# A change to a kernel

A Trainium2 kernel in raw Bass. Each change is traced through the code before it is run; then its result is given, and at the end why.

## The inputs

From the reference program:

~~~python
kernel_name = 'mk_adaln_ffn_d1_seqx_r2_412dc3'
~~~

The reference program's inputs, by name, type and shape:

~~~text
x: float32 [32, 128, 512]
itok_B_0_63: int32 [32]
L0_cond_W: float32 [64, 512, 512]
L0_cond_b: float32 [64, 512]
L0_ffn_w_gate: float32 [1536, 512]
L0_ffn_w_up: float32 [1536, 512]
L0_ffn_w_down: float32 [512, 1536]
~~~

## The kernel

This version passes the check below. Parts that the changes do not touch are left out, as marked.

~~~python
from contextlib import ExitStack
import concourse.bass as bass
from concourse import mybir
B, S, H = 32, 128, 512
CATS = 64
INNER = 1536
BLOCK = 32
P = 128
CHUNK = 512
CHUNKS = B * S // CHUNK
BPC = CHUNK // S
KH = H // P
NT = INNER // P
ROW = NT * CHUNK
PIECE_TILES = 3
PIECE = PIECE_TILES * CHUNK
Q = NT // PIECE_TILES
PIECES = Q * CHUNKS
WCOLS = INNER * H // P
WBLOCKS = WCOLS // BLOCK
TILE_BLOCKS = 512 // BLOCK
SLICES = 3
WSLICES = WCOLS // 512
# ... lines 24 to 26 left out
RING = 4
SPILLED = 19
KEPT = PIECES - SPILLED
AHEAD = 6
PASS2 = {5: (0, 0, 3, 4), 6: (4, 4, 4, 4), 7: (4, 4, 1, 0)}
MSLOTS = 4
# ... lines 33 to 38 stand in the diff
EVEN_AT, ODD_AT = 21, 22
WARM = 11
ACT_QMAX = 32767.0
W_QMAX = 7.0
# ... lines 43 to 46 left out
def adaln_ffn(nc, x, cats, cond_w, cond_b, w_gate, w_up, w_down, out):
# ... lines 48 to 50 left out
    gate_dram = nc.dram_tensor("gate_scratch", (PIECES, P, PIECE), f32, kind="Internal").ap()
    up_dram = nc.dram_tensor("up_scratch", (PIECES, P, PIECE), f32, kind="Internal").ap()
    prod_dram = nc.dram_tensor("product_scratch", (SPILLED, P, PIECE), f32, kind="Internal").ap()
    ctx = ExitStack()
    with ctx:
        arena = ctx.enter_context(nc.sbuf_tensor("arena", [P, 207 * 1024], mybir.dt.uint8))
        base = nc.sbuf_base - 207 * 1024
        def place(name, offset, shape, dt):
            return nc.alloc_sbuf_tensor_at(name, [P] + shape, dt, offset=base + offset)
        K = 1024
        wt_gate = place("wt_gate", 0, [2, KH, INNER], f16)
        prod_ring = place("prod_ring", 0, [RING, PIECE], f32)
        prod_kept = place("prod_kept", 24 * K, [KEPT - 2 * RING, PIECE], f32)
        cond_head = place("cond_head", 24 * K, [CHUNKS - 1, KH, CHUNK], f32)
        xq_head = place("xq_head", 24 * K, [CHUNKS - 1, KH, 2, CHUNK], f16)
        bias_rows = place("bias_rows", 80 * K, [H], f32)
# ... lines 67 to 72 left out
        code = place("code", 80 * K, [2, PIECE], i16)
        sigq = place("sigq", 86 * K, [PIECE], u16)
        cmag = place("cmag", 89 * K, [2, PIECE], i16)
        act_codes = place("act_codes", 0, [PIECES, PIECE], i16)
        wt_up = place("wt_up", 96 * K, [2, KH, INNER], f16)
        wt_down = place("wt_down", 120 * K, [2, NT, H], f16)
        w_ring = place("w_ring", 96 * K, [BPC, KH, H], f32)
        x_ring = place("x_ring", 128 * K, [BPC, H], f32)
        xt = place("xt", 136 * K, [2, KH, S], f32)
        R = 144 * K
        wf = place("wf", R, [WSLICES, 512], f32)
        wparts = place("wparts", R + 24 * K, [WSLICES, 2, 512], f16)
        stage = place("stage", R + 36 * K, [2, PIECE_TILES, CHUNK], f32)
        gate_ring = place("gate_ring", R, [RING, PIECE], f32)
        sig = place("sig", R + 24 * K, [2, PIECE], f32)
        back_ring = place("back_ring", R, [AHEAD, PIECE], f32)
        cond_last = place("cond_last", R + 48 * K, [1, KH, CHUNK], f32)
        xq_last = place("xq_last", R + 48 * K, [1, KH, 2, CHUNK], f16)
        up_ring = place("up_ring", R, [AHEAD, PIECE], f32)
        up_extra = place("up_extra", R + 48 * K, [1, PIECE], f32)
        umag = place("umag", 96 * K, [MSLOTS, PIECE], i16)
        junk = place("junk", 108 * K, [2, PIECE], bf16)
        o_even = place("o_even", 96 * K, [Q, 2, PIECE_TILES, CHUNK], f16)
        o_odd_head = place("o_odd_head", R + 44 * K, [Q // 2, 2, PIECE_TILES, CHUNK], f16)
        o_odd_tail = place("o_odd_tail", 0, [Q // 2, 2, PIECE_TILES, CHUNK], f16)
        gate_odd = place("gate_odd", R, [PIECE], f32)
        ocode = place("ocode", R + 6 * K, [2, PIECE], i16)
        sgn = place("sgn", R + 12 * K, [2, PIECE], i16)
# ... lines 101 to 106 stand in the diff
        ident32 = place("ident32", C + 4608, [P], f32)
        ident16 = place("ident16", C + 5120, [P], f16)
        bias = place("bias", C + 5376, [B, KH], f32)
        cat_f = place("cat_f", C + 5888, [B], f32)
        cat_row = place("cat_row", C + 6016, [B], i32)
# ... lines 112 to 118 left out
        cat_id = place("cat_id", C + 7008, [B], i32)
        assert C + 7136 <= 207 * K
        def cond_chunk_at(i):
            last = isinstance(i, int) and i == CHUNKS - 1
            return cond_last[:, 0:1, :, :] if last else cond_head[:, bass.ds(i, 1), :, :]
        def xq_at(i, part):
            last = isinstance(i, int) and i == CHUNKS - 1
            return xq_last[:, 0:1, :, part, :] if last else xq_head[:, bass.ds(i, 1), :, part, :]
# ... lines 127 to 153 left out
        def o_slot(h, q):
            if h == 0:
                return o_even[:, q, :, :, :]
            return o_odd_head[:, q, :, :, :] if q < Q // 2 else o_odd_tail[:, q - Q // 2, :, :, :]
# ... lines 158 to 163 left out
        def due(count, at, of):
            return -(-(at + 1) * count // of) + -at * count // of
# ... lines 166 to 169 left out
        psum = [ctx.enter_context(nc.psum_tensor(f"bank{n}", [P, CHUNK], f32)) for n in range(6)]
        wt_bank = ctx.enter_context(nc.psum_tensor("wt_bank", [P, 2, KH, P], f16))
        bias_bank = ctx.enter_context(nc.psum_tensor("bias_bank", [P, 512], f32))
        def up_bank(i, n):
            if isinstance(i, int) and i == 2 * CHUNKS - 1 and n >= BANKS:
# ... lines 175 to 179 left out
        def down_bank(h, r):
            if h == 0:
                return psum[r][:, :]
            if r < 2:
                return psum[BPC + r][:, :]
            if r == 2:
                return wt_bank[:, :, :, :].rearrange("p h k n -> p (h k n)").bitcast(f32)
            return bias_bank[:, :]
        TURN_BANKS = (wt_bank, bias_bank, psum[5], psum[4], psum[3], psum[2])
        def turn_bank(n):
            bank = TURN_BANKS[n if n < len(TURN_BANKS) else n % 2]
            if bank is wt_bank:
                return wt_bank[:, :, :, :]
            return bank[:, :].bitcast(f16).rearrange("p (h k n) -> p h k n", h=2, k=KH)
        def sem(name):
            return ctx.enter_context(nc.semaphore(name))
        idx_in, bias_in, wgate_in, wup_in = sem("idx_in"), sem("bias_in"), sem("wgate_in"), sem("wup_in")
        w_in = [sem(f"w_in{n}") for n in range(BPC)]
        w_head_in = [sem(f"w_head_in{n}") for n in range(HALVED)]
        halves_copied = sem("halves_copied")
        x_in = [sem(f"x_in{n}") for n in range(BPC)]
        ident_made, kx_made, spare_made = sem("ident_made"), sem("kx_made"), sem("spare_made")
        onehot_made, bias_summed, bias_ready = sem("onehot_made"), sem("bias_summed"), sem("bias_ready")
        x_turned, x_copied = sem("x_turned"), sem("x_copied")
# ... lines 204 to 208 left out
        wt_ready = [sem(f"wt_ready{n}") for n in range(SLICES)]
# ... lines 210 to 227 left out
        up_again_in = [sem(f"up_again_in{n}") for n in range(2)]
        gate_again_in = [sem(f"gate_again_in{n}") for n in range(2)]
        sgn_made, signed_made = sem("sgn_made"), sem("signed_made")
        ucode_made, prod_used = sem("ucode_made"), sem("prod_used")
# ... lines 232 to 237 stand in the diff
        third_high, third_ready = sem("third_high"), sem("third_ready")
        head_signs, head_codes = sem("head_signs"), sem("head_codes")
        part_max, all_max = sem("part_max"), sem("all_max")
        scalar_step, scale_ready = sem("scalar_step"), sem("scale_ready")
        pm = [scalar_column() for _ in range(8)]
        am = [scalar_column() for _ in range(8)]
        (WG, COND, WU, WD, GATE, ACTV, UP, PROD) = range(8)
# ... lines 245 to 249 left out
        c_o, s_o, k_o, k_y = (scalar_column() for _ in range(4))
# ... lines 251 to 253 left out
        x_flat = x
        wg_view = w_gate.rearrange("(n p) h -> p n h", p=P)
        wu_view = w_up.rearrange("(n p) h -> p n h", p=P)
        wd_view = w_down.rearrange("(m p) i -> p m i", p=P)
        wf_down = wf[:, :, :].rearrange("p (m j) c -> p m (j c)", m=KH)
        def piece_rows(dram, n):
            return dram[bass.ds(n, 1), :, :].rearrange("a p n -> (a p) n")
        def held(eng, value):
            if not isinstance(value, int):
# ... lines 263 to 266 left out
        def _(sp):
            def load_x_batch(i, r, first):
                b = BPC * i + r
                if not first:
                    turned = held(sp, b - BPC + 1)
                    sp.wait_ge(idx_in, 16)
                    sp.wait_ge(x_turned, turned)
                sp.dma_start(x_ring[:, r, :],
                             x_flat[bass.ds(b, 1), :, :].rearrange("a s d -> (a s) d")).then_inc(x_in[r], 16)
            def load_w_batch(i, r, first):
                b = BPC * i + r
                cat = sp.value_load(cat_id[0:1, bass.ds(b, 1)], min_val=0, max_val=CATS - 1)
                sp.wait_ge(idx_in, 16)
# ... lines 280 to 287 left out
            sp.dma_start(cat_id[0:1, :], cats.rearrange("(a n) -> a n", a=1)).then_inc(idx_in, 16)
            for r in range(2):
                load_x_batch(0, r, True)
            sp.wait_ge(idx_in, 16)
            for r in range(BPC):
# ... lines 293 to 309 stand in the diff
                sp.wait_ge(idx_in, 16)
                sp.wait_ge(wdown_maxed, m + 1)
                sp.dma_start(wd_tile[:, :], wd_view[:, bass.ds(m, 1), :].rearrange("p a i -> p (a i)"))\
                    .then_inc(wdown_tile_in, 16)
            sp.wait_ge(w_low, 2 * WSLICES)
            for m in range(KH):
                sp.dma_start(wf_down[:, m, :], wd_view[:, m, :]).then_inc(wdown_in[m], 16)
            def load_gate(j):
                n = gate_piece(j)
                sp.wait_ge(stage_out[n % Q % 2], stored(n, 0))
# ... lines 320 to 323 left out
            sp.wait_ge(w_low, 3 * WSLICES)
# ... lines 325 to 338 left out
            def load_up(p):
# ... lines 340 to 344 left out
                else:
                    sp.wait_ge(tile_done, 2 * NT * CHUNKS)
                sp.wait_ge(stage_out[n % Q % 2], stored(n, 1))
# ... lines 348 to 353 left out
            def load_x(b, r):
                sp.dma_start(x_res[:, r % 2, :], x_flat[bass.ds(b, 1), :, :].rearrange("a s d -> (a s) d"))\
# ... lines 356 to 358 left out
            for q, at in ((0, EVEN_AT), (1, ODD_AT)):
                sp.wait_ge(umag_made, max_of(at) + 1)
                load_gate_again(q, q)
                load_up(LOADED - 2 + q)
            sp.wait_ge(tile_copied, 2 * NT * CHUNKS)
# ... lines 364 to 371 left out
            for n in range(Q + 1):
                sp.wait_ge(umag_made, PIECES - 1 if n == 0 else PIECES)
                sp.wait_ge(ucode_made, n + 1)
                sp.wait_ge(sgn_made, n + 1)
                load_again(n + 2, n)
            for n in range(Q + 1, 2 * Q + 1):
                sp.wait_ge(ucode_made, n + 1)
# ... lines 379 to 385 stand in the diff
                        sp.wait_ge(ucode_made, used)
                        sp.wait_ge(sgn_made, used)
                        load_again(Q * i + 2 * Q + r + 3, r + 1)
                    made = held(sp, BPC * i + r + 1)
                    sp.wait_ge(idx_in, 16)
# ... lines 391 to 405 stand in the diff
                pool.wait_ge(part_max, which + 1)
                nc.gpsimd.partition_all_reduce(am[which], pm[which], P, RMAX).then_inc(all_max, 1)
            for which in range(PROD + 1):
                over_partitions(which)
        @block.scalar
        def _(act):
            act.dma_start(cat_row[0:CATS, :], cats.rearrange("(a n) -> a n", a=1).to_broadcast([CATS, B]))\
                .then_inc(bias_in, 16)
            act.dma_start(bias_rows[0:CATS, :], cond_b).then_inc(bias_in, 16)
# ... lines 415 to 421 left out
            def high_part(w, n, slot, used):
                act.wait_ge(w_stepped, WSLICES * w + n + 1)
                if used:
                    act.wait_ge(wt_ready[slot], used)
                nc.scalar.activation(wparts[:, bass.ds(slot, 1), 0, :].rearrange("p a c -> p (a c)"),
                                     wf[:, bass.ds(n, 1), :].rearrange("p a c -> p (a c)"),
                                     ACT.Copy, scale=w_mul[w]).then_inc(w_high, 1)
            def copy_wt(n):
                act.wait_ge(w_turned, n + 1)
                nc.scalar.activation(wt_gate[:, :, :, n * P:(n + 1) * P], turn_bank(n), ACT.Copy).then_inc(w_copied, 1)
            def turn_wt(w, it, j):
                n = WSLICES * w + SLICES * it + j
# ... lines 434 to 440 left out
            def cond_chunk(i, first, weights=None):
                for r in range(BPC):
                    copy_xt(i, r, first)
                    if weights == 1 and r == 1:
                        act.wait_ge(wscale_ready, 1)
                    if weights is not None and r >= weights:
                        high_part(0, BPC * (i - 4) + r - 1, BPC * (i - 4) + r - 1, 0)
# ... lines 448 to 465 left out
            def copy_tile(i, n, first, dram, side):
                q, t = n // PIECE_TILES, NT * i + n
                done = 16 * (Q // 2) * i + 16 * (q // 2)
                if n % PIECE_TILES == 0 and (not first or q >= 2):
                    act.wait_ge(stage_out[q % 2], done)
                    act.wait_ge(piece_maxed, Q * i + q - 1)
# ... lines 472 to 540 left out
            def up_magnitude(k):
# ... lines 542 to 549 left out
                if LOADED <= k < LOADED + 2:
                    if k == LOADED:
                        act.wait_ge(tile_copied, 2 * NT * CHUNKS)
# ... lines 553 to 559 left out
            def first_up_codes(cols, signs, codes):
                nc.scalar.activation(sgn[:, 0, cols], gate_again(0)[:, cols], ACT.Sign).then_inc(signs, 1)
                nc.scalar.activation(ocode[:, 0, cols], up_again(0)[:, cols], ACT.Copy, scale=k_u).then_inc(codes, 1)
            def up_codes(i, first):
                for q in range(1 if first else 0, Q):
                    act.wait_ge(gate_again_in[q % 2], 32 * i + (16 if q < 2 else 32))
                    if not first or q >= 2:
                        act.wait_ge(signed_made, Q * i + q - 1)
                    nc.scalar.activation(sgn[:, q % 2, :], gate_again(q), ACT.Sign).then_inc(sgn_made, 1)
                    if not first or q >= 2:
                        act.wait_ge(up_again_in[q % 2], 32 * i + (0 if q < 2 else 16))
                    if not first or q >= 2:
                        act.wait_ge(o_ready, Q * i + q - 1)
# ... lines 573 to 583 left out
            first_up_codes(TAIL, sgn_made, ucode_made)
            act.wait_ge(umag_made, PIECES)
            up_codes(0, True)
            with act.Fori(1, CHUNKS) as i:
                up_codes(i, False)
        @block.tensor
        def _(pe):
            def spare_matmuls(count):
# ... lines 592 to 598 stand in the diff
                pe.wait_ge(x_in[r], 16 * i + 16)
                if not first or r >= 2:
                    pe.wait_ge(x_copied, b - 1)
                by_part = x_ring[:, r, :].rearrange("s (p k) -> s k p", k=KH)
                for k in range(KH):
                    mm = nc.tensor.transpose(psum[4 + r % 2][:, k * S:(k + 1) * S], by_part[:, k, :], ident32[:, :])
                mm.then_inc(x_turned, 1)
            def cond_matmul(i, r, first, last=False, between=None):
# ... lines 607 to 611 left out
                if last:
                    pe.wait_ge(cond_copied, B - BPC + 1)
                for m in range(KH):
                    bank = psum[0] if last and m < KH // 2 else psum[r]
                    for k in range(KH):
                        mm = nc.tensor.matmul(bank[:, m * S:(m + 1) * S], w_ring[:, r, k, m * P:(m + 1) * P],
                                              xt[:, r % 2, k, :], start=(k == 0), stop=(k == KH - 1))
                    if last and m == KH // 2 - 1:
                        mm.then_inc(last_half_done, 1)
                    if between and m == KH // 2 - 1:
                        between()
                mm.then_inc(cond_done, 1)
            def cond_halves(r, between):
                pe.wait_ge(x_copied, r + 1)
                for ks in (range(KH // 2), range(KH // 2, KH)):
                    if ks.start and between:
                        between()
                    pe.wait_ge(w_in[r] if ks.start else w_head_in[r], 16)
# ... lines 630 to 637 stand in the diff
                mm.then_inc(cond_done, 1)
            def turn_w(n):
                pe.wait_ge(w_low, n + 1)
                if n >= len(TURN_BANKS):
                    pe.wait_ge(w_copied, n - 5 if n < len(TURN_BANKS) + 2 else n - 1)
                elif TURN_BANKS[n] is psum[3]:
                    pe.wait_ge(cond_copied, B)
                elif TURN_BANKS[n] is psum[2]:
                    pe.wait_ge(cond_copied, B - 1)
                elif TURN_BANKS[n] is psum[4] or TURN_BANKS[n] is psum[5]:
                    pe.wait_ge(x_copied, B)
                for h in range(2):
                    for k in range(KH):
                        mm = nc.tensor.transpose(turn_bank(n)[:, h, k, :], wparts[:, n, h, k * P:(k + 1) * P], ident16[:, :])
                mm.then_inc(w_turned, 1)
            def sum_bias_and_turn():
                pe.wait_ge(onehot_made, 1)
                for m in range(KH):
                    mm = nc.tensor.matmul(bias_bank[:, m * B:(m + 1) * B], bias_rows[0:CATS, m * P:(m + 1) * P],
                                          onehot[0:CATS, :], start=True, stop=True)
# ... lines 658 to 664 stand in the diff
                cond_matmul(0, 3, True, False, lambda: turn_x(1, 0, False))
            def cond_chunk(i, first, last):
                for r in range(BPC):
                    if r < BPC - 1:
                        turn_x(i, r + 1, first)
                    elif not last:
# ... lines 671 to 677 stand in the diff
                cond_chunk(i, False, False)
            cond_chunk(CHUNKS - 1, False, True)
            def tile_matmul(i, c, n, wt, first):
                t = NT * i + n
                bank = up_bank(i, n)
                if isinstance(i, int) and i == 2 * CHUNKS - 1 and n >= BANKS:
# ... lines 684 to 687 left out
                for k in range(KH):
                    if first and n == 0:
                        pe.wait_ge(xq_ready, k + 1)
                    w_hi, w_lo = (wt[:, h, k, n * P:(n + 1) * P] for h in range(2))
                    x_hi, x_lo = (xq_at(c, h)[:, :, k, :].rearrange("p a s -> p (a s)") for h in range(2))
                    nc.tensor.matmul(bank, w_hi, x_hi, start=(k == 0), stop=False)
                    nc.tensor.matmul(bank, w_hi, x_lo, start=False, stop=False)
                    mm = nc.tensor.matmul(bank, w_lo, x_hi, start=False, stop=(k == KH - 1))
                mm.then_inc(tile_done, 1)
            def gate_chunk(i):
                first = isinstance(i, int) and i == 0
                if not first:
                    pe.wait_ge(xq_ready, KH + i)
                for n in range(NT):
# ... lines 702 to 704 left out
                    if first and n < WSLICES - TURNED:
# ... lines 706 to 720 left out
            def down_tile(h, q, r, t):
                k, bank = PIECE_TILES * q + t, down_bank(h, r)
                o_hi, o_lo = (o_slot(h, q)[:, part, t, r * P:(r + 1) * P] for part in range(2))
                nc.tensor.matmul(bank, o_hi, wt_down[:, 0, k, :], start=(k == 0), stop=False)
                nc.tensor.matmul(bank, o_hi, wt_down[:, 1, k, :], start=False, stop=False)
                return nc.tensor.matmul(bank, o_lo, wt_down[:, 0, k, :], start=False, stop=(k == NT - 1))
            def piece_by_thirds(q):
                for t in range(PIECE_TILES):
                    last = t == PIECE_TILES - 1
                    k, count = PIECE_TILES * q + t, q + 1 if last else (PIECE_TILES - 1) * q + t + 1
                    pe.wait_ge(ohigh_made if last else third_high, count)
                    for r in range(BPC):
                        o_hi = o_slot(0, q)[:, 0, t, r * P:(r + 1) * P]
                        for part in range(2):
                            nc.tensor.matmul(down_bank(0, r), o_hi, wt_down[:, part, k, :],
                                             start=(k == 0 and part == 0), stop=False)
                    pe.wait_ge(o_ready if last else third_ready, count)
                    for r in range(BPC):
                        o_lo = o_slot(0, q)[:, 1, t, r * P:(r + 1) * P]
                        mm = nc.tensor.matmul(down_bank(0, r), o_lo, wt_down[:, 0, k, :], start=False, stop=False)
                mm.then_inc(piece_used, 1)
            def down_quarter(i, h, q, first):
                pe.wait_ge(o_ready, Q * i + q + 1)
                for r in range(BPC):
                    if q == 0 and not first:
                        pe.wait_ge(y_made, BPC * (i - 2) + r + 1)
                    for t in range(PIECE_TILES):
                        mm = down_tile(h, q, r, t)
                    if q == Q - 1:
# ... lines 750 to 755 stand in the diff
            pe.wait_ge(max_used, PIECES - 1)
            for n in range(WARM):
                nc.tensor.matmul(down_bank(1, 1), wt_down[:, 0, n, 0:P], wt_down[:, 0, n, :], start=True, stop=True)
            for h in range(2):
                for q in range(Q):
                    if h == 0 and q < 2:
# ... lines 762 to 771 stand in the diff
            def link(ins):
                steps[0] += 1
                ins.then_inc(scalar_step, 1)
                dve.wait_ge(scalar_step, steps[0])
# ... lines 776 to 779 left out
            for n in (1, 2, 4, 8, 16):
                link(V.tensor_scalar(ramp[:, n:2 * n], ramp[:, 0:n], float(n), None, ALU.add))
            link(V.transpose(ramp_turned[:, :], ramp[:, :]))
            for g in range(P // 32):
                mine = slice(32 * g, 32 * g + 32)
                done = V.tensor_scalar(ident32[mine, mine], ramp[mine, :], ramp_turned[mine, 0:1], None, ALU.is_equal)
                if g < P // 32 - 1:
# ... lines 787 to 789 left out
            for g in range(CATS // 32):
                mine = slice(32 * g, 32 * g + 32)
                link(V.tensor_scalar(part_f[mine, :], ramp_turned[mine, 0:1], 32.0 * g, None, ALU.add))
            V.tensor_copy(ident16[:, :], ident32[:, :]).then_inc(ident_made, 1)
            dve.wait_ge(bias_in, 32)
# ... lines 795 to 797 left out
            def weight_steps(w, which):
                link(V.tensor_scalar(wstep[:, w, :], wstep[:, w, :], 1.0 / W_QMAX, TINY, ALU.mult, ALU.max))
                link(V.reciprocal(wrecip[:, w, :], wstep[:, w, :]))
                V.tensor_reduce(pm[which], wstep[:, w, :], AX.X, ALU.max).then_inc(part_max, 1)
            def weight_scale(w, which):
                dve.wait_ge(all_max, which + 1)
                mul_i, div_i, e_i = (a.bitcast(i32) for a in (w_mul[w], w_div[w], tmp[1]))
                link(V.tensor_scalar(tmp[0], am[which], W_QMAX, None, ALU.mult))
                link(V.tensor_scalar(e_i, tmp[0].bitcast(i32), 23, None, ALU.logical_shift_right))
                link(V.tensor_scalar(tmp[2].bitcast(i32), e_i, -1.0, 268.0, ALU.mult, ALU.add))
                link(V.tensor_scalar(mul_i, tmp[2].bitcast(i32), 23, None, ALU.logical_shift_left))
                link(V.tensor_scalar(tmp[2].bitcast(i32), e_i, 14.0, None, ALU.subtract))
                steps[0] += 1
                V.tensor_scalar(div_i, tmp[2].bitcast(i32), 23, None, ALU.logical_shift_left).then_inc(scalar_step, 1)
                dve.wait_ge(scalar_step, steps[0])
                V.tensor_copy(tmp[0], am[which]).then_inc(wscale_ready, 1)
            def blocks(a, w, n):
                return a[:, w, bass.ds(n * TILE_BLOCKS, TILE_BLOCKS)].unsqueeze(2).to_broadcast([P, TILE_BLOCKS, BLOCK])
            def quantise_slice(w, n):
                count = WSLICES * w + n + 1
                flat = wf[:, bass.ds(n, 1), :].rearrange("p a c -> p (a c)")
                by_block = wf[:, bass.ds(n, 1), :].rearrange("p a (g e) -> p (a g) e", e=BLOCK)
                V.tensor_tensor(by_block, by_block, blocks(wrecip, w, n), ALU.mult).then_inc(w_scaled, 1)
                dve.wait_ge(w_scaled, count)
                V.tensor_scalar(flat, flat, ROUND, ROUND, ALU.add, ALU.subtract).then_inc(w_rounded, 1)
                dve.wait_ge(w_rounded, count)
                V.tensor_tensor(by_block, by_block, blocks(wstep, w, n), ALU.mult).then_inc(w_stepped, 1)
            def low_part(w, n, slot):
                dve.wait_ge(w_high, WSLICES * w + n + 1)
                dve.wait_ge(w_stepped, WSLICES * w + n + 1)
                high, low = (wparts[:, bass.ds(slot, 1), h, :].rearrange("p a c -> p (a c)") for h in range(2))
                V.scalar_tensor_tensor(out=low, in0=wf[:, bass.ds(n, 1), :].rearrange("p a c -> p (a c)"),
                                       scalar=w_mul[w], in1=high, op0=ALU.mult, op1=ALU.subtract).then_inc(w_low, 1)
            def add_bias(i, r):
                b = BPC * i + r
                dve.wait_ge(cond_done, b + 1)
                if isinstance(i, int) and b < HALVED:
# ... lines 835 to 841 stand in the diff
                V.tensor_tensor(cond_chunk_at(i)[:, :, :, r * S:(r + 1) * S].rearrange("p a k s -> p (a k) s"),
                                psum[r][:, :].rearrange("p (k s) -> p k s", k=KH),
                                bias[:, bass.ds(b, 1), :].rearrange("p a k -> p (a k)").unsqueeze(2).to_broadcast([P, KH, S]),
                                ALU.add).then_inc(cond_copied, 1)
            def cond_chunk(i, weights=None, between=None):
                for r in range(BPC):
                    if weights is not None:
                        n = BPC * (i - 4) + r
                        quantise_slice(0, n)
                        if r >= weights:
                            low_part(0, n - 2, n - 2)
                    add_bias(i, r)
                    if between:
                        between(r)
                dve.wait_ge(cond_copied, BPC * i + BPC)
                V.tensor_reduce(cond_max[:, bass.ds(i, 1)],
                                cond_chunk_at(i).rearrange("p a k s -> p (a k s)"),
                                AX.X, ALU.max, apply_absolute_value=True)
            dve.wait_ge(bias_summed, 1)
            V.tensor_copy(bias[:, :, :], bias_bank[:, 0:KH * B].rearrange("p (k b) -> p b k", k=KH)).then_inc(bias_ready, 1)
# ... lines 862 to 884 stand in the diff
                link(V.tensor_reduce(cond_max[:, at:at + 1], cond_last[:, 0, ks, cols], AX.XY, ALU.max,
                                     apply_absolute_value=True))
            old = (BPC - 1) * S
            for r in range(BPC - 1):
                if r < 2:
                    low_part(0, WSLICES - 2 + r, WSLICES - 2 + r)
                add_bias(CHUNKS - 1, r)
            dve.wait_ge(cond_copied, B - 1)
            last_max(CHUNKS - 1, slice(0, old))
            for half in range(2):
                ks = slice(half * KH // 2, (half + 1) * KH // 2)
                if half == 0:
                    dve.wait_ge(last_half_done, 1)
                else:
                    dve.wait_ge(cond_done, B)
                V.tensor_tensor(cond_last[:, 0, ks, old:CHUNK],
                                psum[half * (BPC - 1)][:, ks.start * S:ks.stop * S].rearrange("p (k s) -> p k s", s=S),
                                bias[:, B - 1, ks].unsqueeze(2).to_broadcast([P, KH // 2, S]),
                                ALU.add).then_inc(cond_copied if half else last_half_copied, 1)
                if half == 0:
                    dve.wait_ge(last_half_copied, 1)
                else:
                    dve.wait_ge(cond_copied, B)
                last_max(CHUNKS + half, slice(old, CHUNK), ks)
            V.tensor_reduce(pm[COND], cond_max[:, :], AX.X, ALU.max).then_inc(part_max, 1)
            dve.wait_ge(all_max, COND + 1)
            link(V.tensor_scalar(s_x, am[COND], 1.0 / ACT_QMAX, TINY, ALU.mult, ALU.max))
            V.reciprocal(k_x, s_x).then_inc(kx_made, 1)
            dve.wait_ge(kx_made, 1)
            def split_codes(i, k=None):
# ... lines 915 to 918 left out
                V.tensor_scalar(high, code, ROUND32, ROUND32, ALU.add, ALU.subtract).then_inc(xhigh_made, 1)
# ... lines 920 to 922 left out
            def x_codes(i):
                whole = cond_chunk_at(i).rearrange("p a k s -> p (a k s)")
                V.tensor_scalar(xcode[:, :], whole, k_x, None, ALU.mult).then_inc(xcode_made, 1)
                dve.wait_ge(xcode_made, i + 1)
                split_codes(i)
            def piece_max(i, q, side):
                dve.wait_ge(tile_copied, NT * (CHUNKS * side + i) + PIECE_TILES * (q + 1))
                V.tensor_reduce(tile_max[:, side, bass.ds(Q * i + q, 1)], stage[:, q % 2, :, :].rearrange("p t c -> p (t c)"),
                                AX.X, ALU.max, apply_absolute_value=True).then_inc(piece_maxed, 1)
            def last_piece_max(side):
                for n, (a, b) in enumerate(((0, PIECE_TILES - 1), (PIECE_TILES - 1, PIECE_TILES))):
                    if n and side:
                        dve.wait_ge(tile_done, 2 * NT * CHUNKS)
                        part = up_bank(2 * CHUNKS - 1, NT - 1)
                    else:
                        dve.wait_ge(tile_copied, NT * CHUNKS * (side + 1) - PIECE_TILES + b)
                        part = stage[:, 1, a:b, :].rearrange("p t c -> p (t c)")
# ... lines 940 to 947 left out
            def gate_chunk(i, w):
                it = i if w == 1 else i - 4
                last = isinstance(i, int) and i == CHUNKS - 1
# ... lines 951 to 979 left out
            V.tensor_scalar(xcode[:, 0:CHUNK], cond_head[:, 0, 0, :], k_x, None, ALU.mult).then_inc(xcode_made, 1)
# ... lines 981 to 987 left out
            dve.wait_ge(wup_in, 16)
# ... lines 989 to 1025 left out
            def code_magnitude(j):
# ... lines 1027 to 1029 left out
                V.tensor_scalar(cmag[:, j % 2, :], code[:, j % 2, :], -1.0, None, ALU.mult).then_inc(neg_made, 1)
                dve.wait_ge(neg_made, mags_to(j))
                V.tensor_tensor(cmag[:, j % 2, :], code[:, j % 2, :], cmag[:, j % 2, :], ALU.max).then_inc(mag_vector, 1)
            def max_step(j):
# ... lines 1034 to 1044 left out
                if SPILLED + RING <= j < PIECES - RING:
                    at = j - SPILLED - RING
                    dve.wait_ge(tile_done, NT * (CHUNKS + -(-(6 * at + 6) // 8)))
                V.tensor_tensor_reduce(product_at(j), cmag[:, j % 2, :], sigq[:, :], 1.0, 0.0, ALU.mult, ALU.max,
                                       p_max[:, j:j + 1]).then_inc(product_made, 1)
            def act_step(m):
                n = gate_piece((SPILLED + m) % PIECES)
                used = -(-(3 * (n + 1) - 24) // 8)
                if used > 0 and 3 * n < 80:
                    dve.wait_ge(tile_done, NT * (CHUNKS + min(used, CHUNKS - 1)))
# ... lines 1055 to 1062 left out
                V.tensor_scalar(act_piece(n), src, k_p, None, ALU.mult).then_inc(act_made, 1)
# ... lines 1064 to 1095 left out
            def product_max(k):
# ... lines 1097 to 1099 left out
                V.tensor_tensor_reduce(junk[:, k % 2, :], act_piece(max_piece(k)), umag[:, k % MSLOTS, :], 1.0, 0.0,
                                       ALU.mult, ALU.max, o_max[:, k:k + 1]).then_inc(max_used, 1)
# ... lines 1102 to 1106 left out
            def signed_up(i, q):
                dve.wait_ge(ucode_made, Q * i + q + 1)
                dve.wait_ge(sgn_made, Q * i + q + 1)
                V.tensor_tensor(ocode[:, q % 2, :], ocode[:, q % 2, :], sgn[:, q % 2, :], ALU.mult).then_inc(signed_made, 1)
            def signed_third(q, t):
                cols, last = slice(t * CHUNK, (t + 1) * CHUNK), t == PIECE_TILES - 1
                dve.wait_ge(head_codes if q == 0 and t == 0 else ucode_made, q + 1)
                dve.wait_ge(head_signs if q == 0 and t == 0 else sgn_made, q + 1)
                V.tensor_tensor(ocode[:, q, cols], ocode[:, q, cols], sgn[:, q, cols], ALU.mult)\
                    .then_inc(signed_made if last else third_signed, 1)
            step_from_max(PROD, o_max[:, :], c_o, s_o, k_o, lambda: signed_third(0, 0))
            dve.wait_ge(scale_ready, R_PROD)
            def codes_by_thirds(q):
                for t in range(PIECE_TILES):
                    cols, last = slice(t * CHUNK, (t + 1) * CHUNK), t == PIECE_TILES - 1
# ... lines 1122 to 1125 left out
                    dve.wait_ge(signed_made if last else third_signed, count)
                    V.scalar_tensor_tensor(out=ocode[:, q, cols], in0=act_codes[:, q, cols], scalar=k_o,
                                           in1=ocode[:, q, cols], op0=ALU.mult, op1=ALU.mult)\
                        .then_inc(prod_used if last else third_coded, 1)
                    dve.wait_ge(prod_used if last else third_coded, count)
                    V.tensor_scalar(high, ocode[:, q, cols], ROUND32, ROUND32, ALU.add, ALU.subtract)\
                        .then_inc(ohigh_made if last else third_high, 1)
                    dve.wait_ge(ohigh_made if last else third_high, count)
                    V.tensor_tensor(low, ocode[:, q, cols], high, ALU.subtract)\
                        .then_inc(o_ready if last else third_ready, 1)
            def product_codes(i, q, h, first, last=False):
# ... lines 1137 to 1139 left out
                V.scalar_tensor_tensor(out=ocode[:, q % 2, :], in0=act_piece(n), scalar=k_o, in1=ocode[:, q % 2, :],
                                       op0=ALU.mult, op1=ALU.mult).then_inc(prod_used, 1)
                dve.wait_ge(prod_used, n + 1)
                if not first and q < Q - 1:
                    dve.wait_ge(piece_used, (Q - 1) * (i - 2) + q + 1)
                elif not first:
                    dve.wait_ge(out_done, BPC * (i - 1))
# ... lines 1147 to 1149 left out
                V.tensor_tensor(low, ocode[:, q % 2, :], high, ALU.subtract).then_inc(o_ready, 1)
                if not (last and q == Q - 1):
                    signed_up(i + (q + 1) // Q, (q + 1) % Q)
            def finish_tile(i, r, h, first):
                dve.wait_ge(out_done, BPC * i + r + 1)
                dve.wait_ge(xres_in[r % 2], 32 * i + (16 if r < 2 else 32))
                if not first or r >= 2:
                    dve.wait_ge(y_out_done[r % 2], 32 * i + (0 if r < 2 else 16))
                V.scalar_tensor_tensor(out=y_out[:, r % 2, :], in0=down_bank(h, r), scalar=k_y, in1=x_res[:, r % 2, :],
                                       op0=ALU.mult, op1=ALU.add).then_inc(y_made, 1)
            for h in range(2):
                for q in range(Q):
                    if h == 0 and q < 2:
                        codes_by_thirds(q)
                        if q:
                            signed_up(0, q + 1)
                            link(V.tensor_scalar(s_o, capped, c_o, None, ALU.mult))
                            V.tensor_scalar(k_y, s_o, w_div[2], None, ALU.mult).then_inc(ky_made, 1)
# ... lines 1168 to 1172 left out
            def down_pair(pair, first, last):
                for h in range(2):
                    i = 2 * pair + h
                    for q in range(Q):
                        product_codes(i, q, h, False, last and h == 1)
                        finish_tile(i - 2, q, h, first and h == 0)
            down_pair(1, True, False)
# ... lines 1180 to 1188 stand in the diff
    import numpy as _np
    import concourse.bacc as _bacc
    from concourse import mybir as _mybir
    from concourse.bass_utils import run_bass_kernel_spmd as _run
# ... lines 1193 to 1198 left out
    for i, (shape, dtype) in enumerate(_OUTS):
# ... lines 1200 to 1205 left out
~~~

## The check

Each version is built for the chip and then run in the instruction-level simulator with its race detector on. The run must end, and the outputs must be finite and agree with the reference within bounds. A version can fail by a data race, a semaphore race, a deadlock, NaN or inf, wrong values, a read of memory that it has not written, or a refusal by the build. The simulator fills memory that was never written with NaN and refuses most reads of bytes that still belong to an earlier tile.

## Change 1, to the kernel above

~~~diff
--- before.py
+++ after.py
@@ -33,6 +33,7 @@
 ACT_MAG = 3
 TURNED = 7
 HALVED = 2
+GATE_AT = 6
 LOCAL = 4
 LOADED = PIECES - LOCAL
 UP_SLOTS = (5, 0, 1, 2, 3, 4, 6, 5, 0, 1, 2, 3, 4, 6, 5, 0, 1, 2, 3, 4, 6, 5, 0, 1, 2, 6, 3, 4)
@@ -101,6 +102,8 @@
         gate_even = place("gate_even", R + 30 * K, [PIECE], f32)
         x_res = place("x_res", R + 36 * K, [2, H], f32)
         y_out = place("y_out", R + 40 * K, [2, H], f32)
+        x_tail = place("x_tail", R + 30 * K, [2, H], f32)
+        y_tail = place("y_tail", R, [2, H], f32)
         C = R + 56 * K
         wstep = place("wstep", C, [3, WBLOCKS], f32)
         wrecip = place("wrecip", C + 2304, [3, WBLOCKS], f32)
@@ -232,6 +235,9 @@
         ocode_made, ohigh_made, o_ready = sem("ocode_made"), sem("ohigh_made"), sem("o_ready")
         xres_in = [sem(f"xres_in{n}") for n in range(2)]
         y_out_done = [sem(f"y_out_done{n}") for n in range(2)]
+        xtail_in, ytail_made = sem("xtail_in"), sem("ytail_made")
+        ytail_out = [sem(f"ytail_out{n}") for n in range(3)]
+        left_done, right_done = sem("left_done"), sem("right_done")
         ky_made = sem("ky_made")
         out_done, y_made, piece_used = sem("out_done"), sem("y_made"), sem("piece_used")
         third_signed, third_coded = sem("third_signed"), sem("third_coded")
@@ -293,17 +299,17 @@
                 load_w_batch(0, r, True)
                 if 1 <= r < BPC - 1:
                     load_x_batch(0, r + 1, True)
-            def load_chunk(i, gate_parts):
+            def load_chunk(i):
                 for r in range(BPC):
                     load_x_batch(i, r, False)
                     load_w_batch(i, r, False)
-                    if r in gate_parts:
-                        at = SLICES * gate_parts[r]
-                        sp.dma_start(wf[:, at:at + SLICES, :], wg_view[:, at:at + SLICES, :]).then_inc(wgate_in, 16)
-            load_chunk(1, {3: 0})
-            load_chunk(2, {0: 1, 1: 2, 3: 3})
-            with sp.Fori(3, CHUNKS) as i:
-                load_chunk(i, {})
+                    if isinstance(i, int) and 0 <= BPC * i + r - GATE_AT < WSLICES:
+                        n = BPC * i + r - GATE_AT
+                        sp.dma_start(wf[:, n, :], wg_view[:, n, :]).then_inc(wgate_in, 16)
+            for i in range(1, 5):
+                load_chunk(i)
+            with sp.Fori(5, CHUNKS) as i:
+                load_chunk(i)
             sp.wait_ge(w_low, WSLICES)
             sp.dma_start(wf[:, :, :], wu_view).then_inc(wup_in, 16)
             with sp.Fori(0, KH) as m:
@@ -379,7 +385,7 @@
                 sp.wait_ge(sgn_made, n + 1)
                 load_again(n + 2, n)
             def finish_chunk(i, pairs_left, last):
-                for r in range(BPC):
+                for r in range(BPC // 2 if last else BPC):
                     if r < pairs_left:
                         used = held(sp, Q * i + 2 * Q + r + 2)
                         sp.wait_ge(idx_in, 16)
@@ -391,15 +397,22 @@
                     sp.wait_ge(y_made, made)
                     sp.dma_start(out[bass.ds(BPC * i + r, 1), :, :].rearrange("a s h -> (a s) h"),
                                  y_out[:, r % 2, :]).then_inc(y_out_done[r % 2], 16)
-                    if not last or r < 2:
+                    if not last:
                         load_x(BPC * i + r + 2, r)
             with sp.Fori(0, CHUNKS - 3) as i:
                 finish_chunk(i, BPC, False)
             finish_chunk(CHUNKS - 3, 1, False)
             finish_chunk(CHUNKS - 2, 0, False)
+            sp.wait_ge(sgn_made, PIECES - 1)
+            sp.dma_start(x_tail[:, :, :], x_flat[B - 2:B, :, :].rearrange("a s d -> s a d")).then_inc(xtail_in, 16)
             finish_chunk(CHUNKS - 1, 0, True)
+            for n, (b, cols) in enumerate(((B - 2, slice(0, H)), (B - 1, slice(0, H // 2)), (B - 1, slice(H // 2, H)))):
+                sp.wait_ge(ytail_made, n + 1)
+                sp.dma_start(out[b, :, cols], y_tail[:, b - B + 2, cols]).then_inc(ytail_out[n], 16)
             for r in range(2):
-                sp.wait_ge(y_out_done[r], 16 * B // 2)
+                sp.wait_ge(y_out_done[r], 16 * (B - 2) // 2)
+            for n in range(3):
+                sp.wait_ge(ytail_out[n], 16)
         @block.gpsimd
         def _(pool):
             def over_partitions(which):
@@ -592,7 +605,7 @@
                 for _ in range(count):
                     nc.tensor.matmul(psum[1][:, :], spare[:, 0:P], spare[:, :], start=True, stop=True)
             pe.wait_ge(spare_made, 1)
-            spare_matmuls(8)
+            spare_matmuls(9)
             pe.wait_ge(ident_made, 1)
             def turn_x(i, r, first):
                 b = BPC * i + r
@@ -630,8 +643,8 @@
                     for m in range(KH):
                         if r and m == 1:
                             pe.wait_ge(bias_ready, 1)
-                        if r and m == 2:
-                            pe.wait_ge(halves_copied, 1)
+                        if r and m >= 2:
+                            pe.wait_ge(halves_copied, m - 1)
                         for k in ks:
                             mm = nc.tensor.matmul(half_bank(r, m)[:, m * S:(m + 1) * S], w_ring[:, r, k, m * P:(m + 1) * P],
                                                   xt[:, r % 2, k, :], start=(k == 0), stop=(k == KH - 1))
@@ -658,7 +671,9 @@
                 mm.then_inc(bias_summed, 1)
                 turn_x(0, 1, True)
             def first_cond_chunk():
-                cond_halves(0, sum_bias_and_turn)
+                sum_bias_and_turn()
+                spare_matmuls(3)
+                cond_halves(0, None)
                 cond_halves(1, lambda: turn_x(0, 2, True))
                 pe.wait_ge(cond_copied, 1)
                 cond_matmul(0, 2, True, False, lambda: turn_x(0, 3, True))
@@ -671,7 +686,6 @@
                         turn_x(i + 1, 0, False)
                     cond_matmul(i, r, first, last and r == BPC - 1)
             turn_x(0, 0, True)
-            spare_matmuls(5)
             first_cond_chunk()
             pe.wait_ge(cond_copied, HALVED)
             with pe.Fori(1, CHUNKS - 1) as i:
@@ -750,6 +764,29 @@
                         mm.then_inc(out_done, 1)
                 if q < Q - 1:
                     mm.then_inc(piece_used, 1)
+            def last_quarter(q):
+                pe.wait_ge(o_ready, PIECES - Q + q + 1)
+                for r in range(BPC - 1):
+                    if q == 0:
+                        pe.wait_ge(y_made, BPC * (CHUNKS - 3) + r + 1)
+                    for t in range(PIECE_TILES):
+                        mm = down_tile(1, q, r, t)
+                    if q == Q - 1:
+                        mm.then_inc(out_done, 1)
+                if q == 0:
+                    pe.wait_ge(y_made, BPC * (CHUNKS - 2) + 1)
+                for half, bank in enumerate((down_bank(1, BPC - 1), down_bank(0, 0))):
+                    cols = slice(half * H // 2, (half + 1) * H // 2)
+                    for t in range(PIECE_TILES):
+                        k = PIECE_TILES * q + t
+                        o_hi, o_lo = (o_slot(1, q)[:, part, t, (BPC - 1) * P:BPC * P] for part in range(2))
+                        nc.tensor.matmul(bank[:, cols], o_hi, wt_down[:, 0, k, cols], start=(k == 0), stop=False)
+                        nc.tensor.matmul(bank[:, cols], o_hi, wt_down[:, 1, k, cols], start=False, stop=False)
+                        mm = nc.tensor.matmul(bank[:, cols], o_lo, wt_down[:, 0, k, cols], start=False, stop=(k == NT - 1))
+                    if q == Q - 1:
+                        mm.then_inc(right_done if half else left_done, 1)
+                if q < Q - 1:
+                    mm.then_inc(piece_used, 1)
             for j in range(SLICES):
                 pe.wait_ge(wt_ready[j], 64 * KH)
             pe.wait_ge(tile_copied, 2 * NT * CHUNKS)
@@ -762,10 +799,14 @@
                         piece_by_thirds(q)
                     else:
                         down_quarter(h, h, q, True)
-            with pe.Fori(1, CHUNKS // 2) as pair:
+            with pe.Fori(1, CHUNKS // 2 - 1) as pair:
                 for h in range(2):
                     for q in range(Q):
                         down_quarter(2 * pair + h, h, q, False)
+            for q in range(Q):
+                down_quarter(CHUNKS - 2, 0, q, False)
+            for q in range(Q):
+                last_quarter(q)
         @block.vector
         def _(dve):
             steps = [0]
@@ -835,7 +876,7 @@
                     for m in (0, 3, 1, 2):
                         done = V.tensor_scalar(cond_head[:, 0, m, r * S:(r + 1) * S], half_bank(r, m)[:, m * S:(m + 1) * S],
                                                bias[:, b, m:m + 1], None, ALU.add)
-                        if m == 3:
+                        if m in (0, 3):
                             done.then_inc(halves_copied, 1)
                     done.then_inc(cond_copied, 1)
                     return
@@ -862,23 +903,22 @@
             dve.wait_ge(bias_ready, 1)
             cond_chunk(0)
             def gate_blocks(m):
-                dve.wait_ge(wgate_in, 16 * m + 16)
+                dve.wait_ge(wgate_in, 16 * SLICES * (m + 1))
                 part = WBLOCKS // KH
                 V.tensor_reduce(wstep[:, 0, m * part:(m + 1) * part],
                                 wf[:, SLICES * m:SLICES * (m + 1), :].rearrange("p n (g e) -> p (n g) e", e=BLOCK),
                                 AX.X, ALU.max, apply_absolute_value=True).then_inc(wblocks_maxed, 1)
             def in_chunk_3(r):
-                if r < 3:
-                    gate_blocks(r + 1)
-                if r == 2:
+                if r == 1:
+                    gate_blocks(2)
+                if r == 3:
+                    gate_blocks(3)
                     dve.wait_ge(wblocks_maxed, KH)
                     weight_steps(0, WG)
-                if r == 3:
-                    weight_scale(0, WG)
-            cond_chunk(1)
-            cond_chunk(2, None, lambda r: gate_blocks(0) if r == 3 else None)
+            cond_chunk(1, None, lambda r: gate_blocks(0) if r == 3 else None)
+            cond_chunk(2, None, lambda r: gate_blocks(1) if r == 2 else None)
             cond_chunk(3, None, in_chunk_3)
-            cond_chunk(4, 2)
+            cond_chunk(4, 2, lambda r: weight_scale(0, WG) if r == 0 else None)
             with dve.Fori(5, CHUNKS - 1) as i:
                 cond_chunk(i, 0)
             def last_max(at, cols, ks=slice(0, KH)):
@@ -1180,9 +1220,19 @@
             with dve.Fori(2, CHUNKS // 2 - 1) as pair:
                 down_pair(pair, False, False)
             down_pair(CHUNKS // 2 - 1, False, True)
-            for h in range(2):
-                for r in range(BPC):
-                    finish_tile(CHUNKS - 2 + h, r, h, False)
+            for r in range(BPC):
+                finish_tile(CHUNKS - 2, r, 0, False)
+            for r in range(2):
+                finish_tile(CHUNKS - 1, r, 1, False)
+            dve.wait_ge(out_done, B - 1)
+            dve.wait_ge(xtail_in, 16)
+            V.scalar_tensor_tensor(out=y_tail[:, 0, :], in0=down_bank(1, 2), scalar=k_y, in1=x_tail[:, 0, :],
+                                   op0=ALU.mult, op1=ALU.add).then_inc(ytail_made, 1)
+            for half, bank in enumerate((down_bank(1, BPC - 1), down_bank(0, 0))):
+                cols = slice(half * H // 2, (half + 1) * H // 2)
+                dve.wait_ge(right_done if half else left_done, 1)
+                V.scalar_tensor_tensor(out=y_tail[:, 1, cols], in0=bank[:, cols], scalar=k_y, in1=x_tail[:, 1, cols],
+                                       op0=ALU.mult, op1=ALU.add).then_inc(ytail_made, 1)
 _INS = ['x', 'itok_B_0_63', 'L0_cond_W', 'L0_cond_b', 'L0_ffn_w_gate', 'L0_ffn_w_up', 'L0_ffn_w_down']
 _OUTS = [((B, S, H), 'float32')]
 def kernel(**inputs):
~~~

### Trace

1. The hunks in diff order.
- Constants: `GATE_AT = 6`.
- `x_tail` at R+30K and `y_tail` at R, 4 KiB each, overlaying `gate_even` and `gate_odd`.
- New semaphores `xtail_in`, `ytail_made`, `ytail_out[3]`, `left_done`, `right_done`.
- Sync queue: twelve one-slice gate loads replace four three-slice loads, and chunks 3 and 4 become Python iterations.
- Sync tail: two `y_out` stores in the last chunk, one `x_tail` load, three `y_tail` stores and new final waits.
- Tensor queue: spare matmuls go 8 to 9; the later 5 become 3 after `sum_bias_and_turn`, which moves ahead of `cond_halves(0)`. `halves_copied` is waited per m. `last_quarter` handles chunk 7.
- Vector: `halves_copied` is incremented at m 0 and 3; `gate_blocks`, `weight_steps` and `weight_scale` move; a new tail follows chunk 6.

2. Gate slices. WCOLS = 1536·512/128 = 6144, so WSLICES = 12. The guard `0 <= BPC * i + r - GATE_AT < WSLICES` holds for b = 6..17. `range(1, 5)` covers b = 4..19, so all twelve are issued, and `Fori(5, CHUNKS)` covers the rest. Source `wg_view[:, n, :]` and target `wf[:, n, :]` are both [128, 512]. `wgate_in` reaches 192, and `16 * SLICES * (m + 1)` gives 48, 96, 144, 192.

3. Can these waits hang? `gate_blocks(0)` follows `add_bias` of b=7 and needs slice 2, issued with b=8. That x load needs x_turned 5, already met once b=7 is done. `gate_blocks(1)` follows b=10 and needs b=11 (x_turned 8). `gate_blocks(2)` follows b=13 and needs b=14 (11). `gate_blocks(3)` follows b=15 and needs b=17 (14). The w loads' slot wait is left out; reuse of a four-slot ring needs only conditioning of b−4, which precedes these points.

4. Can a later load's increment satisfy `wgate_in` early? The Trainium skill's DMA page warns that DMAs in flight sharing one semaphore can fill an intermediate count. Slice 3 can be in flight when the wait for 48 runs, so on silicon the exposure is real. The older form had it too: its wait for 16 ran at b=11 with loads after b=7, 8 and 9 possibly outstanding, and no chain led from that wait to their issue. The increments still come from one queue alone, and the number of possible in-flight loads does not change the kind of exposure. This remains a small residual, not a newly created kind of wait.

5. Weight steps. All four reductions precede `dve.wait_ge(wblocks_maxed, KH)` and `weight_steps(0, WG)` at chunk 3, r=3. `quantise_slice(0, 0)` in chunk 4 then has `wrecip`, whose write is linked. `weight_scale` runs after `add_bias(4, 0)`; the first `low_part` comes at r=2, and the scalar engine waits `wscale_ready` at r=1. Is there a cycle? `add_bias` of b=16 needs cond_done 17. Before that matmul the tensor queue turns b=17, needing x_copied 16. The scalar engine copies b=16 and b=17 before it waits for the scale, so no cycle. Quantising writes `wf` only after the wait for all 192.

6. Spare matmuls. They write `psum[1]`; the three moved ones still precede every conditioning matmul in `cond_halves(0, None)`, and the skill's TensorE page states that matmuls complete in program order. Nobody reads `psum[1]` then. The placement of `spare` is left out, so an overlay there cannot be judged. `sum_bias_and_turn` waits `onehot_made`, produced before the vector engine waits `bias_summed`; `turn_x(0, 1, True)` has no x_copied wait. No cycle.

7. `halves_copied`. Vector order is m = 0, 3, 1, 2, so for r=0 the count is 1 after reading m=0's bank and 2 after m=3's. The tensor queue waits 1 before m=2 and 2 before m=3. Formerly m=2 waited until both were read. This is safe if r=1's m=2 reuses the m=0 bank and its m=3 reuses the m=3 bank; the body of `half_bank` is left out. Two increments for two reused banks fit that reading. r=1's own increments (3, 4) come after cond_done 2, hence after these waits.

8. `x_tail`. Does R+30K..34K still hold a gate piece? Piece 0's TAIL part makes sgn_made 1, and pieces 1..31 add one each, so count 31 means piece 30 (q=2, even) has been read by Sign. `sp.wait_ge(sgn_made, PIECES - 1)` is exactly that. Which buffer `gate_again(2)` names is left out; the names give `gate_even`. `x_res` begins at R+36K, so no overlap. Shapes [128, 2, 512] agree on both sides.

9. `y_tail` over `gate_odd`, R..R+4K. Piece 31 is its last user. The vector engine runs `signed_up(7, 3)`, which waits sgn_made 32, before any tail write. `ocode` starts at R+6K. Closed by `dve.wait_ge(sgn_made, Q * i + q + 1)`.

10. Counts at the tail. `load_x` runs for b up to 29, so each `xres_in` reaches 15·16 = 240, and `finish_tile(7, 0)` waits 32·7+16 = 240. Its `y_out_done` wait is 224, stores up to b=26 or b=27. The last chunk stores b=28 and 29 after y_made 29 and 30; the final waits are 16·30/2 = 240. Each `ytail_out` has one store.

11. `last_quarter` banks. For r = 0..2 it waits y_made 21..23, the old values for chunk 7. Column halves go to `bias_bank` and `psum[0]`, after y_made 25: that covers chunk 5's r=3 (24) and chunk 6's r=0, which read those two banks. Each start is at k=0 only, and the two groups lie in different banks, so neither clears the other's bits. Both halves accumulate k = 0..11 over the four quarters. Columns 0:256 and 256:512 fit a bank.

12. Does y_made 25 close a cycle? The vector engine reaches `finish_tile(6, 0)` after `product_codes(7, 0..3)` and `finish_tile(5, *)`. Those need piece_used up to 18 and out_done 24, all from chunks up to 5. `finish_tile(6, 0)` needs out_done 25 from `down_quarter(6, ...)`, queued before `last_quarter(0)`. The sync queue loads gate piece 31 in `finish_chunk(5, 1, False)` before waiting y_made 21. No cycle. The loop `Fori(1, 3)` covers chunks 2..5, then 6 and 7 follow.

13. Final reads. out_done gets 28 + 3 = 31, matching `dve.wait_ge(out_done, B - 1)`, and `xtail_in` precedes the first `x_tail` read. `left_done` sits on the left half's last matmul; the vector read of `bias_bank` then overlaps only writes to `psum[0]`, another bank. Each instruction has one PSUM tensor input and writes SBUF. The three stores wait ytail_made 1, 2, 3, in vector order.

14. Weighing. No certain fault appears. The riskiest new access is the right half in `psum[0]`, closed by `pe.wait_ge(y_made, BPC * (CHUNKS - 2) + 1)`. Residuals are the unseen `half_bank` mapping and `spare` placement, and the shared `wgate_in`; of these a data race on the loosened bank wait would be met first. A pass is forecast.

Verdict before the run: it passes the check (chance of passing: 84 in 100).

### Result

The version failed with a semaphore race.

~~~text
SemaphoreRace: DVE (I-5108) waits for semaphore $102 wgate_in >= 48, which can be met by SP (I-283) (incremented it to 48) and also by SP (I-323) (incremented it to 80): on hardware the wait may pass after either.
~~~

## Trying a fix

Step 4 found this and wrongly let it pass. DVE's `wgate_in >= 48` should count slices 0 to 2; I-323's increment to 80 belongs to slice 4, unordered with them. Before each later group, SP must wait for `16 * n`, without further semaphores.

~~~diff
--- before.py
+++ after.py
@@ -306,4 +306,6 @@
                     if isinstance(i, int) and 0 <= BPC * i + r - GATE_AT < WSLICES:
                         n = BPC * i + r - GATE_AT
+                        if n and n % SLICES == 0:
+                            sp.wait_ge(wgate_in, 16 * n)
                         sp.dma_start(wf[:, n, :], wg_view[:, n, :]).then_inc(wgate_in, 16)
             for i in range(1, 5):
~~~

Slices 3, 6 and 9 are now issued only after 48, 96 and 144 have arrived, so every later increment follows those that the matching vector wait counts; 192 is the total. The added waits depend only on loads already issued, so they close no cycle. No slot, semaphore or count changes. What remains is a second fault behind this one, at the unseen `half_bank` mapping or in the new tail. Chance of passing: 86 in 100.

The patched version passed the check.

The pass confirms that holding back each later group closes the race, and the feared second fault did not show; nothing was run on a chip. The patch cures the fault. With further semaphores, one per group would also do. The sync queue's later `x` and weight loads now stand behind the landing of each of the first three groups, an overlap given up.

## Why change 1 failed

A wait for a count is sound if every uncounted increment is ordered after the wait or after the counted increments. Before the change, the b=11 weight load behind the first three gate loads likely protected the first wait. On a chip the reduction could take block maxima over stale `wf` bytes.

The trace in hindsight. Step 4 asked the right question, then closed it with "The older form had it too", and step 14 left it a residual. Its premise that the older loads after b=7, 8 and 9 were "possibly outstanding" at the wait was never tested.

In the old code the first wait followed `add_bias` of b=11, whose matmul needs the weight load of b=11, issued after those three gate loads. The Trainium skill's DMA page says that an engine's increment lands after its earlier writes, so if all of them spread over the same 16 engines, they had landed. The later waits, from b=12, stood equally behind the fourth load. This is the likely protection; the lines that issue and await the weight load are left out.

The new wait after b=7 stands behind slices 0 and 1 only, since slice 2 is issued behind the b=8 loads. Moving `gate_blocks(0)` from `cond_chunk(2, ...)` to `cond_chunk(1, ...)` showed that. If the old protection was as described, the exposure was new, against "not a newly created kind of wait". Step 14 also expected a data race on the bank wait first; the patched version passed with that wait untouched.

To carry over. When loads sharing one counting semaphore are split or their waits moved earlier, check for each intermediate count that every later load's increment is ordered after the wait or after the counted increments, unless the waiter already knows the awaited loads to have landed, as was likely here before the change; otherwise, for example, hold the later loads back until that count is reached, or give each awaited group its own semaphore and wait for its full total.
